# A change to a kernel

A Trainium2 kernel in raw Bass. Each change is traced through the code before it is run; then its result is given, and at the end why.

## The kernel

This version passes the check below. Parts that the changes do not touch are left out, as marked.

~~~python
import concourse.bass as bass
# ... lines 2 to 8 stand in the diff
    x_t: bass.AP,
    w_pack: bass.AP,
    a_nat: bass.AP,
    b_nat: bass.AP,
    b1: bass.AP,
    ids: bass.AP,
    kinds_g: bass.AP,
    out: bass.AP,
    sizes,
):
    fp32 = mybir.dt.float32
    bf16 = mybir.dt.bfloat16
    f32r = mybir.dt.float32r
    i32 = mybir.dt.int32
    ALU = mybir.AluOpType
    ACT = mybir.ActivationFunctionType
    B, S, D, L, R, A = sizes
    P = 128
    NS = S // P
    ND = D // P
# ... lines 29 to 35 stand in the diff
    K = TH + 2
    F0 = 64
    M = 128
    DZ = D + 2
    NEG = -1e30
    BIG = 1e38
    LOG2E = 1.4426950408889634
    ROUND = 12582912.0
    LN2_HI = 0.693359375
    LN2_LO = -2.12194440e-4
# ... lines 46 to 52 stand in the diff
    ONE_TWO = struct.unpack("<f", struct.pack("<I", 0x3F803F80))[0]
    NUDGE_TWO = struct.unpack("<f", struct.pack("<I", 0x38B538B5))[0]
    ctx = ExitStack()
    with ctx:
        def sb(name, shape, dt=fp32):
            return ctx.enter_context(nc.sbuf_tensor(name, shape, dt))
        def sem(name):
            return ctx.enter_context(nc.semaphore(name))
        x1 = sb("x1", [P, B, NS, DZ])
        xT = sb("xT", [P, RING, ND, S])
# ... lines 63 to 70 stand in the diff
        b_in = sb("b_in", [K, L * D])
        wall = sb("wall", [P, L, ND, M])
        wsel = sb("wsel", [P, V, ND, M])
        hB = sb("hB", [K, L * D], f32r)
        rB = sb("rB", [K, L * D])
        wallB = sb("wallB", [P, L, D], f32r)
        strip = sb("strip", [P, G - 2 + P])
        mask = sb("mask", [P, NT, NS, S], bf16)
        ident = sb("ident", [P, P])
        identb = sb("identb", [P, P], bf16)
        ones = sb("ones", [P, P])
        spare = sb("spare", [P, 1])
        own = sb("own", [L * R, L])
        fold = sb("fold", [L * R, L, A])
        biasL = sb("biasL", [L + 1, M])
        hot = sb("hot", [L + 1, 2, B])
        bias = sb("bias", [P, B])
        ids_i = sb("ids_i", [L, 2, B], i32)
        ids_f = sb("ids_f", [L, 2, B])
        part = sb("part", [P, 1])
        low = sb("low", [F0, 1])
        sign = sb("sign", [F0, 1])
        tab = sb("tab", [L, S])
        tab_j = sb("tab_j", [L, S])
        tab_a = sb("tab_a", [L, 1])
        tab_b = sb("tab_b", [L, 1])
        forbidden = sb("forbidden", [G, NT])
        rounds = sb("rounds", [G, 2])
        cnt = sb("cnt", [P, B, NS])
        kindr_i = sb("kindr_i", [G, NG], i32)
        kindr = sb("kindr", [G, NG])
# ... lines 102 to 115 stand in the diff
        rz = sb("rz", [P, 2, NS])
        lB = w_in[:, 0:ND * L * R].rearrange("p (c k) -> p c k", c=ND)
        at = ND * L * R
        w1 = w_in[:, at:at + ND * A].rearrange("p (c a) -> p c a", c=ND)
        at += ND * A
        lAT = w_in[:, at:at + L * ND * R].rearrange("p (l c r) -> p l c r", l=L, c=ND)
        at += L * ND * R
        embT = w_in[:, at:at + ND * L].rearrange("p (c l) -> p c l", c=ND)
        at += ND * L
        v2 = w_in[:, at:at + 1]
# ... lines 126 to 129 left out
        score_ps = [bank[6], bank[7]]
        turn_ps = bank[6]
        arg_ps = [bank[0], bank[1]]
# ... lines 133 to 135 left out
        b_loaded = sem("b_loaded")
# ... lines 137 to 158 left out
        hB_ready = sem("hB_ready")
        rB_ready = sem("rB_ready")
        wallB_ready = sem("wallB_ready")
# ... lines 162 to 165 left out
        th_ready = sem("th_ready")
        tanh_ready = sem("tanh_ready")
        t_ready = sem("t_ready")
        lora_done = sem("lora_done")
        scored = sem("scored")
        x1_ready = sem("x1_ready")
        carried = sem("carried")
        x1_pool = sem("x1_pool")
        row = sem("row")
        n_link = sem("n_link")
# ... lines 176 to 188 stand in the diff
        yl_ready = sem("yl_ready")
        pooled = sem("pooled")
        z_ready = sem("z_ready")
        r_ready = sem("r_ready")
# ... lines 193 to 202 stand in the diff
            else:
                eng.wait_ge(x1_ready, b - pool_adds(b) + 1)
        def wait_x1(eng, b):
            if on_pool(b):
                eng.wait_ge(x1_pool, pool_adds(b) + 1)
            else:
                eng.wait_ge(x1_ready, b - pool_adds(b) + 1)
        @block.sync
        def _(sp):
            def load_xT(b, n):
                if b >= RING:
                    sp.wait_ge(projected, b + n - RING)
                sp.dma_start(xT[:, b % RING:b % RING + n, :, :], x_t[:, b:b + n, :, :]
                             ).then_inc(xT_loaded[b // 2 % (RING // 2)], 16)
            def load_x(b):
                sp.dma_start(x1[:, b:b + 2, :, 0:D].rearrange("p b c d -> p (b c) d"),
                             x_n[:, b:b + 2, :, :].rearrange("p b c d -> p (b c) d")
                             ).then_inc(x_loaded[b // 2], 16)
# ... lines 221 to 231 stand in the diff
            load_xT(2, 2)
            load_x(0)
            for b in range(4, B, 2):
                load_xT(b, 2)
# ... lines 236 to 250 stand in the diff
            for k in range(V):
                sp.wait_ge(stored[k], 16 * (B // V + (k == (B - 1) % V)))
        @block.gpsimd
        def _(pool):
            done = [0]
            def const(ins):
                done[0] += 1
                ins.then_inc(consts, 1)
                pool.wait_ge(consts, done[0])
            const(nc.gpsimd.memset(ones[:], 1.0))
            nc.gpsimd.affine_select(out=ident[:], in_=ones[:], compare_op=ALU.is_equal, fill=0.0, base=0,
                                    pattern=[[-1, P]], channel_multiplier=1).then_inc(ident_ready, 1)
            const(nc.gpsimd.affine_select(out=own[:], in_=ones[0:L * R, 0:L], compare_op=ALU.is_ge, fill=0.0, base=0,
# ... lines 264 to 268 left out
            nc.gpsimd.memset(strip[:], 0.0).then_inc(strip_clear, 1)
# ... lines 270 to 273 left out
            const(nc.gpsimd.memset(low[:], 0.0))
            for k, (of_a, of_b) in enumerate(((1.0, 1.0), (-1.0, float(S)))):
                for dst, value in ((tab_a, of_a), (tab_b, of_b)):
                    ins = nc.gpsimd.affine_select(out=dst[:], in_=dst[:], compare_op=ALU.not_equal, fill=value, base=-k,
                                                  pattern=[[0, 1]], channel_multiplier=1)
                const(ins)
            nc.gpsimd.tensor_scalar(tab[:], tab_j[:], tab_a[:], tab_b[:], ALU.mult, ALU.add).then_inc(tab_ready, 1)
            nc.gpsimd.affine_select(out=low[:], in_=low[:], compare_op=ALU.not_equal, fill=1.0, base=-(K - 1),
                                    pattern=[[0, 1]], channel_multiplier=1)
            const(nc.gpsimd.affine_select(out=sign[:], in_=ones[0:F0, 0:1], compare_op=ALU.is_ge, fill=0.0, base=-R,
                                          pattern=[[0, 1]], channel_multiplier=1))
            const(nc.gpsimd.affine_select(out=sign[:], in_=sign[:], compare_op=ALU.is_ge, fill=0.0, base=2 * R - 1,
                                          pattern=[[0, 1]], channel_multiplier=-1))
            const(nc.gpsimd.tensor_tensor(low[:], low[:], sign[:], ALU.add))
            nc.gpsimd.tensor_scalar(sign[:], low[:], -2.0, 1.0, ALU.mult, ALU.add).then_inc(signs_ready, 1)
            nc.gpsimd.memset(x1[:, 0:B // 2, :, D:DZ], 1.0)
            nc.gpsimd.memset(x1[:, B // 2:B, :, D:DZ], 1.0).then_inc(tails_ready, 1)
            for t, value in ((0, 1.0), (1, 0.0), (2, 2.0)):
                nc.gpsimd.memset(forbidden[:, t:t + 1], value)
            nc.gpsimd.memset(rounds[:, 0:1], ROUND)
            nc.gpsimd.memset(rounds[:, 1:2], -ROUND).then_inc(tails_ready, 1)
            def language(b):
                return pool.value_load(ids_i[0:1, 0, b:b + 1], min_val=0, max_val=L - 1)
            def select(b, lang):
                if b >= V:
                    pool.wait_ge(projected, b - V + 1)
                nc.gpsimd.tensor_copy(wsel[:, b % V, :, :], wall[:, bass.ds(lang, 1), :, :].rearrange("p a c n -> p (a c) n")
# ... lines 301 to 314 stand in the diff
                nc.gpsimd.affine_select(out=mask[:, t, c, :], in_=mask[:, t, c, :], compare_op=compare, fill=NEG,
                                        base=base, pattern=[[step, S]], channel_multiplier=-step).then_inc(mask_ready, 1)
            def add_lora(b):
                k = pool_adds(b)
                pool.wait_ge(carried, k + 1)
                pool.wait_ge(x_loaded[b // 2], 16)
                nc.gpsimd.tensor_tensor(x1[:, b, :, 0:D], carry[:, k % 2, :].rearrange("p (c d) -> p c d", c=NS), x1[:, b, :, 0:D],
                                        ALU.add).then_inc(x1_pool, 1)
            pool.wait_ge(ids_loaded, 16)
            first = language(0)
            pool.wait_ge(wall_ready, 3)
# ... lines 326 to 335 stand in the diff
                if b == 9:
                    nc.gpsimd.affine_select(out=identb[:], in_=ones[:], compare_op=ALU.is_equal, fill=0.0, base=0,
                                            pattern=[[-1, P]], channel_multiplier=1).then_inc(ident_ready, 1)
                if b == 10:
                    nc.gpsimd.memset(mask[:].rearrange("p t c n -> p (t c n)").bitcast(fp32), NUDGE_TWO).then_inc(mask_ready, 1)
                    pool.wait_ge(mask_ready, 1)
                if 11 <= b < 11 + NT * NS:
# ... lines 343 to 352 stand in the diff
        def _(pe):
            def language(b):
                return pe.value_load(ids_i[0:1, 0, b:b + 1], min_val=0, max_val=L - 1)
            def kind_of(b):
                return pe.value_load(ids_i[0:1, 1, b:b + 1], min_val=0, max_val=NT - 1)
            def project(b):
                if b % 2 == 0:
                    pe.wait_ge(xT_loaded[b // 2 % (RING // 2)], 16 * (b // RING + 1))
                pe.wait_ge(w_selected, b + 1)
                if b >= 3:
                    pe.wait_ge(tanh_ready, b - 2)
                    pe.wait_ge(t_ready, b - 2)
                for c in range(ND):
                    last = nc.tensor.matmul(proj_ps[b % 3][:, 0:S], wsel[:, b % V, c, :], xT[:, b % RING, c, :],
                                            start=(c == 0), stop=(c == ND - 1))
                last.then_inc(projected, 1)
            def expand(b, lang):
                pe.wait_ge(t_ready, b + 1)
                if b >= 3:
                    wait_bank(pe, b - 3)
                for s in range(NS):
                    last = nc.tensor.matmul(lora_ps[b % 3][:, s * D:(s + 1) * D], tT[:, b % V, s * P:(s + 1) * P],
                                            wallB[:, bass.ds(lang, 1), :].rearrange("p a n -> p (a n)"), start=True, stop=True)
# ... lines 376 to 395 stand in the diff
                    pe.wait_ge(t_ready, B - 2)
                    pe.wait_ge(tanh_ready, B - 2)
                if b == 1:
                    wait_bank(pe, B - 3)
                if b >= 2:
                    pe.wait_ge(q_ready, b - 1)
                nc.tensor.matmul(arg_ps[b % 2][:, :], identb[:],
# ... lines 403 to 410 stand in the diff
                pe.wait_ge(yl_ready, b + 1)
                if b == 0:
                    pe.wait_ge(tanh_ready, B)
                    pe.wait_ge(t_ready, B)
                if b == 1:
                    wait_bank(pe, B - 1)
                if FREED_BY[b] is not None:
                    pe.wait_ge(o_ready, FREED_BY[b] + 1)
                elif SLOTS[b] == 2:
                    pe.wait_ge(f_ready, 2)
                    pe.wait_ge(g_ready, 2)
                for j in range(NS):
# ... lines 423 to 429 stand in the diff
            pe.wait_ge(w_loaded, 16)
            for c in range(ND):
                last = nc.tensor.matmul(bank[0][0:L * R, 0:A], lB[:, c, :], w1[:, c, :], start=(c == 0), stop=(c == ND - 1))
            last.then_inc(G_done, 1)
            for c in range(ND):
                last = nc.tensor.matmul(bank[1][0:L, 0:A], embT[:, c, :], w1[:, c, :], start=(c == 0), stop=(c == ND - 1))
            last.then_inc(bias_mm, 1)
            pe.wait_ge(a_loaded, 16)
            pe.wait_ge(G_ready, 1)
# ... lines 439 to 445 left out
            for c in range(NS):
                last = nc.tensor.matmul(bank[1][:, 192 + c * B:192 + (c + 1) * B], tab[0:NT, c * P:(c + 1) * P], hot[0:NT, 1, :],
                                        start=True, stop=True)
            last.then_inc(bias_mm, 1)
# ... lines 450 to 452 left out
            for b in range(B - 1):
                project(b)
                if B - 7 <= b < B - 4:
                    langs.append(language(b + 4))
                elif B - 4 <= b < B - 2:
                    kinds.append(kind_of(b - B + 4))
                if b == 2:
                    pe.wait_ge(wallB_ready, 1)
                    pe.wait_ge(tT_ones, 1)
                if b >= 2:
# ... lines 463 to 469 stand in the diff
            score(B - 3)
            argument(0, kinds[0])
            expand(B - 2, langs[1])
            score(B - 1)
            expand(B - 1, langs[2])
            argument(1, kinds[1])
            for b in range(B):
# ... lines 477 to 483 stand in the diff
            act.dma_start(a_in[:], a_nat).then_inc(a_loaded, 16)
            act.dma_start(b_in[:], b_nat).then_inc(b_loaded, 16)
            act.wait_ge(consts, 1)
            nc.scalar.activation(spare[:], ones[:, 0:1], ACT.Tanh)
            act.wait_ge(bias_in, 1)
            act.dma_start(biasL[L:L + 1, F0:F0 + A], b1).then_inc(b1_loaded, 16)
            act.dma_start(kindr_i[:], kinds_g).then_inc(kinds_loaded, 16)
            act.wait_ge(w_loaded, 16)
            for k in range(REP):
                last = nc.scalar.copy(wall[:, :, :, k * R:(k + 1) * R], lAT)
            last.then_inc(wall_ready, 1)
# ... lines 495 to 501 stand in the diff
            act.wait_ge(bias_mm, 2)
            nc.scalar.copy(bias[:], bank[1][:, 128:128 + B]).then_inc(bias_ready, 1)
            nc.scalar.copy(cnt[:].rearrange("p b c -> p c b"), bank[1][:, 192:192 + NS * B].rearrange("p (c b) -> p c b", c=NS)
                           ).then_inc(bias_ready, 1)
            act.wait_ge(bias_ready, 1)
            act.wait_ge(tT_ones, 1)
            act.wait_ge(tails_ready, 3)
            def high_t(b):
                act.wait_ge(projected, b + 1)
                if b >= V:
                    act.wait_ge(lora_done, b - V + 1)
                nc.scalar.copy(tT[0:TH, b % V, :], proj_ps[b % 3][0:TH, 0:S]).then_inc(th_ready, 1)
            def squash(b):
                if b >= 2 * V:
                    act.wait_ge(scored, b // 2 * 2 - 2 * V + 2)
                h = b % 2
# ... lines 518 to 543 stand in the diff
                if b >= V:
                    act.wait_ge(pooled, b - V + 1)
                nc.scalar.activation(q[:, b % V, :, :].rearrange("p c n -> p (c n)"), arg_ps[b % 2][:], ACT.Exp, scale=LN2
                                     ).then_inc(q_ready, 1)
            def take(b):
                k = pool_adds(b)
                act.wait_ge(lora_done, b + 1)
                if k >= 2:
                    act.wait_ge(x1_pool, k - 1)
                nc.scalar.copy(carry[:, k % 2, :], lora_ps[b % 3][:]).then_inc(carried, 1)
            for b in range(B):
                high_t(b)
# ... lines 556 to 582 stand in the diff
            def link(ins):
                linked[0] += 1
                ins.then_inc(link_d, 1)
                dve.wait_ge(link_d, linked[0])
            nc.vector.memset(biasL[:], 0.0).then_inc(bias_in, 1)
            link(nc.vector.memset(hot[:], 1.0))
            nc.vector.memset(pre[:, :, 0:1], -BIG)
            nc.vector.memset(suf[:, :, S:S + 1], -BIG)
            nc.vector.memset(tT[:].bitcast(fp32), 1.0).then_inc(tT_ones, 1)
            nc.vector.memset(wallB[:].bitcast(fp32), 0.0).then_inc(rB_ready, 1)
            dve.wait_ge(G_done, 1)
            dve.wait_ge(ident_ready, 3)
            nc.vector.tensor_tensor(fold[:], bank[0][0:L * R, 0:A].rearrange("p (l a) -> p l a", l=1).to_broadcast([L * R, L, A]),
                                    own[:].rearrange("p (l a) -> p l a", a=1).to_broadcast([L * R, L, A]), ALU.mult
                                    ).then_inc(G_ready, 1)
            dve.wait_ge(ids_loaded, 16)
            link(nc.vector.tensor_copy(ids_f[:], ids_i[:]))
            nc.vector.tensor_scalar(hot[0:L, :, :], ids_f[:], part[0:L, :], None, ALU.is_equal)
            dve.wait_ge(bias_mm, 1)
            nc.vector.tensor_copy(biasL[0:L, F0:F0 + A], bank[1][0:L, 0:A]).then_inc(bias_in, 1)
            for c in range(ND):
                dve.wait_ge(folded, c + 1)
                if c == 0:
                    dve.wait_ge(tails_ready, 1)
                nc.vector.tensor_tensor(wall[:, :, c, F0:F0 + A], bank[2 + c][:, 0:L * A].rearrange("p (l a) -> p l a", l=L),
                                        w1[:, c:c + 1, :].to_broadcast([P, L, A]), ALU.add).then_inc(wall_ready, 1)
            dve.wait_ge(b_loaded, 16)
            dve.wait_ge(signs_ready, 1)
            nc.vector.tensor_scalar(rB[:], b_in[:], low[0:K, :], None, ALU.mult).then_inc(rB_ready, 1)
            dve.wait_ge(hB_ready, 1)
            dve.wait_ge(rB_ready, 2)
            nc.vector.scalar_tensor_tensor(wallB[0:K, :, :].rearrange("p l d -> p (l d)"), hB[:].bitcast(fp32),
                                           sign[0:K, :], rB[:], ALU.mult, ALU.add).then_inc(wallB_ready, 1)
            def low_t(b):
                dve.wait_ge(th_ready, b + 1)
                nc.vector.tensor_tensor(tT[TL:TH, b % V, :], proj_ps[b % 3][TL:TH, 0:S], tT[TL:TH, b % V, :].bitcast(fp32),
                                        ALU.subtract).then_inc(t_ready, 1)
            def add_lora(b):
                dve.wait_ge(x_loaded[b // 2], 16)
                dve.wait_ge(lora_done, b + 1)
                nc.vector.tensor_tensor(x1[:, b, :, 0:D], lora_ps[b % 3][:].rearrange("p (c d) -> p c d", c=NS),
                                        x1[:, b, :, 0:D], ALU.add).then_inc(x1_ready, 1)
            def caps(n):
                if n == 0:
                    dve.wait_ge(kinds_loaded, 16)
                    dve.wait_ge(tails_ready, 3)
                    link(nc.vector.tensor_copy(kindr[:], kindr_i[:]))
                elif n == 1:
                    link(nc.vector.tensor_tensor(cap[:], kindr[:].rearrange("p (t g) -> p t g", t=1).to_broadcast([G, NT, NG]),
                                                 forbidden[:].rearrange("p (t g) -> p t g", g=1).to_broadcast([G, NT, NG]),
                                                 ALU.is_equal))
# ... lines 634 to 671 stand in the diff
            dve.wait_ge(tT_ones, 1)
            for b in range(B):
# ... lines 674 to 692 stand in the diff
                    dve.wait_ge(stored[b % V], 16 * (b // V))
                for j in range(NS):
                    last = nc.vector.scalar_tensor_tensor(o[:, b % V, j, :], pool_ps[SLOTS[b]][:, j, 0:D], rz[:, b % 2, j:j + 1],
                                                          x1[:, b, j, 0:D], ALU.mult, ALU.add)
                    if j == NS - 1 or b == B - 1:
                        last.then_inc(o_ready, 1)
# ... lines 699 to 708 stand in the diff
                if SLOTS[b] < SLOTS[b + 1]:
                    z_ps = psum[:, 2 + 2 * SLOTS[b]:6 + 2 * SLOTS[b], D]
                    ins = nc.vector.tensor_tensor(zc[:].rearrange("p b c -> p (b c)"), z_ps,
                                                  cnt[:, b:b + 2, :].rearrange("p b c -> p (b c)"), ALU.mult)
                else:
# ... lines 714 to 735 stand in the diff
            for b in range(B - 2, B):
                k += 1
                output(b, k)
_NAMES = ['x', 'itok_B_0_2', 'itok_B_0_3', 'L0_cond_lora_A', 'L0_cond_lora_B', 'L0_cond_lang_embed',
          'L1_cond_W1', 'L1_cond_b1', 'L1_cond_v']
def laid_out(inputs, np):
    x, kind, lang, lA, lB, emb, w1, b1, v = (np.asarray(inputs[n]) for n in _NAMES)
    B, S, D = x.shape
    L, R, _ = lA.shape
    A = w1.shape[1]
    P = 128
    ND = D // P
    arrays = {
        "x_n": x.reshape(B, S // P, P, D).transpose(2, 0, 1, 3),
        "x_t": x.reshape(B, S, ND, P).transpose(3, 0, 2, 1),
        "w_pack": np.concatenate([
            lB.reshape(L, ND, P, R).transpose(2, 1, 0, 3).reshape(P, -1),
            w1.reshape(ND, P, A).transpose(1, 0, 2).reshape(P, -1),
            lA.reshape(L, R, ND, P).transpose(3, 0, 2, 1).reshape(P, -1),
            emb.reshape(L, ND, P).transpose(2, 1, 0).reshape(P, -1),
            np.concatenate([v, v]).reshape(P, 1),
        ], axis=1),
        "a_nat": lA.reshape(L * R, D),
        "b_nat": np.concatenate([lB.transpose(2, 0, 1).reshape(R, L * D)] * 3 + [emb.reshape(1, L * D)] * 2
# ... lines 760 to 766 stand in the diff
    import numpy as _np
    import concourse.bacc as _bacc
    from concourse import mybir as _mybir
    from concourse.bass_utils import run_bass_kernel_spmd as _run
    nc = _bacc.Bacc("TRN2", target_bir_lowering=False, num_devices=1)
    arrays, sizes = laid_out(inputs, _np)
    B, S, D = sizes[:3]
    args = [nc.dram_tensor(f"in_{k}", a.shape, _mybir.dt.from_np(a.dtype), kind="ExternalInput").ap() for k, a in arrays.items()]
    out = nc.dram_tensor("out", (128, B, S // 128, D), _mybir.dt.float32, kind="ExternalOutput").ap()
# ... lines 776 to 778 left out
    return _np.ascontiguousarray(y.transpose(1, 2, 0, 3).reshape(B, S, D))
~~~

## The check

Each version is built for the chip and then run in the instruction-level simulator with its race detector on. The run must end, and the outputs must be finite and agree with the reference within bounds. A version can fail by a data race, a semaphore race, a deadlock, NaN or inf, wrong values, a read of memory that it has not written, or a refusal by the build. The simulator fills memory that was never written with NaN and refuses most reads of bytes that still belong to an earlier tile.

## Change 1, to the kernel above

~~~diff
--- before.py
+++ after.py
@@ -2,7 +2,10 @@
 from concourse import mybir
 from contextlib import ExitStack
 import struct
-G = 16
+SIZE = (8, 24)
+FIRST = (0, 8)
+G = max(SIZE)
+MOVED = 8
 def lora_prompt_pool_kernel(
     nc: bass.Bass,
     x_n: bass.AP,
@@ -29,7 +32,9 @@
     NT = 3
     V = 4
     RING = 8
-    NG = B // G
+    NG = len(SIZE)
+    NR = 16
+    VY = 8
     REP = 3
     TL = (REP - 1) * R
     TH = REP * R
@@ -46,7 +51,8 @@
     LN2 = 0.6931471805599453
     NUDGE = 6e-5 / LN2
     R0 = 10
-    LAST_ON_POOL = 24
+    LEAD = 4
+    ON_POOL = [b for b in range(B) if b % 2 == 1 and b < 16 or b % 8 == 3 and b >= 16]
     SLOTS = [b % 2 if b < R0 else (b - R0) % 3 for b in range(B)]
     FREED_BY = [max([a for a in range(b) if SLOTS[a] == SLOTS[b]], default=None) for b in range(B)]
     MINUS_TWO = struct.unpack("<f", struct.pack("<I", 0xBF80BF80))[0]
@@ -63,8 +69,8 @@
         tanh = sb("tanh", [2 * A, V, S])
         tT = sb("tT", [P, V, S], f32r)
         q = sb("q", [P, V, NS, S], f32r)
-        yh = sb("yh", [P, V, NS, DZ], f32r)
-        yl = sb("yl", [P, V, NS, DZ], f32r)
+        yh = sb("yh", [P, VY, NS, DZ], f32r)
+        yl = sb("yl", [P, VY, NS, DZ], f32r)
         o = sb("o", [P, V, NS, D])
         w_in = sb("w_in", [P, ND * L * R + ND * A + L * ND * R + ND * L + 1])
         a_in = sb("a_in", [L * R, D])
@@ -102,14 +108,16 @@
         cap = sb("cap", [G, NT, NG])
         n_row = sb("n_row", [G, NG, S])
         f_row = sb("f_row", [G, NG, S])
+        s_row = sb("s_row", [G, S])
+        l_row = sb("l_row", [G, S])
         g_row = sb("g_row", [G, NG, S])
         pre = sb("pre", [G, NG, S + 1])
         suf = sb("suf", [G, NG, S + 1])
         m_row = sb("m_row", [G, NG, 2, S])
         n_part = sb("n_part", [G, NG, 2, S], bf16)
         m_part = sb("m_part", [G, NG, 2, S], bf16)
-        n_arg = sb("n_arg", [P, G, S], bf16)
-        m_arg = sb("m_arg", [P, G, S], bf16)
+        n_arg = sb("n_arg", [P, NR, S], bf16)
+        m_arg = sb("m_arg", [P, NR, S], bf16)
         g_col = sb("g_col", [P, NG, NS, G])
         zc = sb("zc", [P, 2, NS])
         carry = sb("carry", [P, 2, NS * D])
@@ -176,13 +184,15 @@
         n_whole = sem("n_whole")
         m_whole = sem("m_whole")
         parts_link = sem("parts_link")
+        s_copied = sem("s_copied")
+        rest_link = sem("rest_link")
         f_ready = sem("f_ready")
         g_row_ready = sem("g_row_ready")
         g_turned = sem("g_turned")
         g_ready = sem("g_ready")
         n_ready = sem("n_ready")
         m_ready = sem("m_ready")
-        moved = [sem(f"moved{k}") for k in range(3)]
+        moved = [sem(f"moved{k}") for k in range(B // MOVED)]
         arg_ready = sem("arg_ready")
         q_ready = sem("q_ready")
         yh_ready = sem("yh_ready")
@@ -193,10 +203,14 @@
         o_ready = sem("o_ready")
         stored = [sem(f"stored{k}") for k in range(V)]
         block = ctx.enter_context(nc.Block())
+        def group(b):
+            return 1 if b >= FIRST[1] else 0
+        def local(b):
+            return b - FIRST[group(b)]
         def on_pool(b):
-            return b % 2 == 1 and b < LAST_ON_POOL
+            return b in ON_POOL
         def pool_adds(b):
-            return min(b, LAST_ON_POOL) // 2
+            return len([a for a in ON_POOL if a < b])
         def wait_bank(eng, b):
             if on_pool(b):
                 eng.wait_ge(carried, pool_adds(b) + 1)
@@ -221,11 +235,12 @@
             def store(b):
                 sp.wait_ge(o_ready, b + 1)
                 sp.dma_start(out[:, b, :, :], o[:, b % V, :, :]).then_inc(stored[b % V], 16)
-            def move(ready, part_of, g, dst, p0, first, rows, arrived):
+            def move(ready, part_of, b, dst, p0):
+                g = group(b)
                 sp.wait_ge(ready, g + 1)
                 for k in range(2):
-                    sp.dma_start(dst[p0 + k:p0 + k + 1, first:first + rows, :], part_of[first:first + rows, g, k, :]
-                                 ).then_inc(moved[arrived], 16)
+                    sp.dma_start(dst[p0 + k:p0 + k + 1, b % NR:b % NR + MOVED, :],
+                                 part_of[local(b):local(b) + MOVED, g, k, :]).then_inc(moved[b // MOVED], 16)
             sp.dma_start(w_in[:], w_pack).then_inc(w_loaded, 16)
             sp.dma_start(ids_i[:], ids).then_inc(ids_loaded, 16)
             load_xT(0, 2)
@@ -236,15 +251,18 @@
                 load_x(b - 2)
             load_x(B - 2)
             sp.wait_ge(arg_clear, 7)
-            move(n_ready, n_part, 0, n_arg, 0, 0, G, 0)
-            move(m_ready, m_part, 0, m_arg, 2, 0, G, 0)
+            move(n_ready, n_part, 0, n_arg, 0)
+            move(m_ready, m_part, 0, m_arg, 2)
             for b in range(B - 1):
                 store(b)
-                if b == G // 2 - 1 or b == G - 1:
-                    first = 0 if b < G // 2 else G // 2
-                    sp.wait_ge(arg_ready, first + G // 2)
-                    move(n_ready, n_part, 1, n_arg, 0, first, G // 2, 1 + 2 * first // G)
-                    move(m_ready, m_part, 1, m_arg, 2, first, G // 2, 1 + 2 * first // G)
+                if b == 0:
+                    move(n_ready, n_part, MOVED, n_arg, 0)
+                if b == 2:
+                    move(m_ready, m_part, MOVED, m_arg, 2)
+                if b in (MOVED - 1, 2 * MOVED - 1):
+                    sp.wait_ge(arg_ready, b + 1)
+                    move(n_ready, n_part, b + 1 + MOVED, n_arg, 0)
+                    move(m_ready, m_part, b + 1 + MOVED, m_arg, 2)
             for j in range(NS):
                 sp.wait_ge(o_ready, B + j)
                 sp.dma_start(out[:, B - 1, j, :], o[:, (B - 1) % V, j, :]).then_inc(stored[(B - 1) % V], 16)
@@ -301,14 +319,25 @@
                                       ).then_inc(w_selected, 1)
             def n_parts(g):
                 pool.wait_ge(n_whole, g + 1)
-                nc.gpsimd.tensor_copy(n_part[:, g, 0, :], n_row[:, g, :]).then_inc(parts_link, 1)
+                of = slice(0, SIZE[g])
+                nc.gpsimd.tensor_copy(n_part[of, g, 0, :], n_row[of, g, :]).then_inc(parts_link, 1)
                 pool.wait_ge(parts_link, 2 * g + 1)
-                nc.gpsimd.tensor_tensor(n_part[:, g, 1, :], n_row[:, g, :], n_part[:, g, 0, :], ALU.subtract).then_inc(n_ready, 1)
+                nc.gpsimd.tensor_tensor(n_part[of, g, 1, :], n_row[of, g, :], n_part[of, g, 0, :], ALU.subtract).then_inc(n_ready, 1)
+            def rest(g):
+                pool.wait_ge(s_copied, 1)
+                of = slice(0, SIZE[g])
+                nc.gpsimd.tensor_scalar(f_row[of, g, :], n_row[of, g, :], -LN2_HI, None, ALU.mult).then_inc(rest_link, 1)
+                pool.wait_ge(rest_link, 1)
+                nc.gpsimd.tensor_tensor(f_row[of, g, :], f_row[of, g, :], s_row[of, :], ALU.add).then_inc(rest_link, 1)
+                nc.gpsimd.tensor_scalar(l_row[of, :], n_row[of, g, :], -LN2_LO, None, ALU.mult).then_inc(rest_link, 1)
+                pool.wait_ge(rest_link, 3)
+                nc.gpsimd.tensor_tensor(f_row[of, g, :], f_row[of, g, :], l_row[of, :], ALU.add).then_inc(f_ready, 1)
             def m_parts(g):
                 pool.wait_ge(m_whole, g + 1)
-                nc.gpsimd.tensor_copy(m_part[:, g, 0, :], m_row[:, g, 1, :]).then_inc(parts_link, 1)
+                of = slice(0, SIZE[g])
+                nc.gpsimd.tensor_copy(m_part[of, g, 0, :], m_row[of, g, 1, :]).then_inc(parts_link, 1)
                 pool.wait_ge(parts_link, 2 * g + 2)
-                nc.gpsimd.tensor_tensor(m_part[:, g, 1, :], m_row[:, g, 1, :], m_part[:, g, 0, :], ALU.subtract).then_inc(m_ready, 1)
+                nc.gpsimd.tensor_tensor(m_part[of, g, 1, :], m_row[of, g, 1, :], m_part[of, g, 0, :], ALU.subtract).then_inc(m_ready, 1)
             def mask_part(n):
                 c, t = n // NT, n % NT
                 compare, base, step = ((ALU.is_ge, -c * P, 1), (ALU.is_ge, c * P, -1), (ALU.not_equal, c * P, -1))[t]
@@ -326,10 +355,10 @@
             for b in range(B):
                 select(b, first if b == 0 else language(b))
                 if 2 <= b < 6:
-                    part_of = slice((b - 2) * (G // 4), (b - 1) * (G // 4))
+                    part_of = slice((b - 2) * (NR // 4), (b - 1) * (NR // 4))
                     nc.gpsimd.memset(n_arg[:, part_of, :].rearrange("p g n -> p (g n)").bitcast(fp32), MINUS_TWO).then_inc(arg_clear, 1)
                 if 6 <= b < 9:
-                    part_of = ((0, 5), (5, 10), (10, G))[b - 6]
+                    part_of = ((0, 5), (5, 10), (10, NR))[b - 6]
                     pool.wait_ge(arg_zero, 1)
                     nc.gpsimd.memset(m_arg[0:2, part_of[0]:part_of[1], :].rearrange("p g n -> p (g n)").bitcast(fp32), ONE_TWO
                                      ).then_inc(arg_clear, 1)
@@ -343,10 +372,11 @@
                     mask_part(b - 11)
                 if b >= 8 and on_pool(b - 7):
                     add_lora(b - 7)
-                if b == G + 7:
+                if b == 18:
                     n_parts(0)
-                if b == G + 14:
+                if b == 20:
                     m_parts(0)
+            rest(1)
             n_parts(1)
             m_parts(1)
         @block.tensor
@@ -376,20 +406,21 @@
                 last.then_inc(lora_done, 1)
             def score(b):
                 pe.wait_ge(tanh_ready, b + 1)
-                k = b // 2 % (G // 2)
-                nc.tensor.matmul(score_ps[b // G][:, 0:S], strip[:, G - 2 - 2 * k:G - 2 - 2 * k + P], tanh[:, b // 2 % V, :],
-                                 start=(k == 0), stop=(k == G // 2 - 1)).then_inc(scored, 2)
+                g, k = group(b), local(b) // 2
+                nc.tensor.matmul(score_ps[g][:, 0:S], strip[:, G - 2 - 2 * k:G - 2 - 2 * k + P], tanh[:, b // 2 % V, :],
+                                 start=(k == 0), stop=(k == SIZE[g] // 2 - 1)).then_inc(scored, 2)
             def keep_warm(n):
                 for _ in range(n):
                     nc.tensor.matmul(bank[7][:, 0:P], ones[:], ones[:], start=True, stop=True)
             def turn_g(g):
                 pe.wait_ge(g_row_ready, g + 1)
+                n = SIZE[g]
                 for s in range(NS):
-                    last = nc.tensor.transpose(turn_ps[:, s * G:(s + 1) * G], g_row[:, g, s * P:(s + 1) * P], ident[0:G, 0:G])
+                    last = nc.tensor.transpose(turn_ps[:, s * n:(s + 1) * n], g_row[0:n, g, s * P:(s + 1) * P], ident[0:n, 0:n])
                 last.then_inc(g_turned, 1)
             def argument(b, kind):
-                if b in (0, G, G + G // 2):
-                    pe.wait_ge(moved[(0, G, G + G // 2).index(b)], 64)
+                if b % MOVED == 0:
+                    pe.wait_ge(moved[b // MOVED], 64)
                 if b == 0:
                     pe.wait_ge(mask_ready, 1 + NT * NS)
                     pe.wait_ge(ident_ready, 4)
@@ -403,8 +434,8 @@
                                  mask[:, bass.ds(kind, 1), :, :].rearrange("p a c n -> p (a c n)"),
                                  start=True, stop=False)
                 for s in range(NS):
-                    last = nc.tensor.matmul(arg_ps[b % 2][:, s * S:(s + 1) * S], n_arg[:, b % G, s * P:(s + 1) * P],
-                                            m_arg[:, b % G, :], start=False, stop=(s == NS - 1))
+                    last = nc.tensor.matmul(arg_ps[b % 2][:, s * S:(s + 1) * S], n_arg[:, b % NR, s * P:(s + 1) * P],
+                                            m_arg[:, b % NR, :], start=False, stop=(s == NS - 1))
                 last.then_inc(arg_ready, 1)
             def pool_rows(b):
                 pe.wait_ge(q_ready, b + 1)
@@ -423,7 +454,7 @@
                     for s in range(NS):
                         for k, part_y in enumerate((yh, yl)):
                             last = nc.tensor.matmul(pool_ps[SLOTS[b]][:, j, 0:DZ], q[:, b % V, s, j * P:(j + 1) * P],
-                                                    part_y[:, b % V, s, :], start=(s + k == 0), stop=(s + k == NS))
+                                                    part_y[:, b % VY, s, :], start=(s + k == 0), stop=(s + k == NS))
                 last.then_inc(pooled, 1)
             pe.wait_ge(consts, 1)
             keep_warm(5)
@@ -463,7 +494,7 @@
                     expand(b - 2, language(b - 2))
                 if b >= 3 and b % 2 == 1:
                     score(b - 2)
-                if b == G + 7:
+                if b == 15:
                     turn_g(0)
             project(B - 1)
             expand(B - 3, langs[0])
@@ -477,7 +508,7 @@
                 pool_rows(b)
                 if b + 2 < B:
                     argument(b + 2, kind_of(b + 2))
-                if b == 4:
+                if b == 2:
                     turn_g(1)
         @block.scalar
         def _(act):
@@ -495,7 +526,7 @@
             act.wait_ge(strip_clear, 1)
             for h in range(2):
                 nc.scalar.copy(strip[h * A:(h + 1) * A, G - 2 + h:G - 1 + h], v2[h * A:(h + 1) * A, :]).then_inc(strip_ready, 1)
-            nc.scalar.activation(m_arg[:].rearrange("p g n -> p (g n)").bitcast(fp32), ones[:, 0:1].to_broadcast([P, G * S // 2]),
+            nc.scalar.activation(m_arg[:].rearrange("p g n -> p (g n)").bitcast(fp32), ones[:, 0:1].to_broadcast([P, NR * S // 2]),
                                  ACT.Copy, scale=0.0).then_inc(arg_zero, 1)
             act.wait_ge(b_loaded, 16)
             nc.scalar.copy(hB[:], b_in[:]).then_inc(hB_ready, 1)
@@ -518,26 +549,30 @@
                 nc.scalar.activation(tanh[h * A:(h + 1) * A, b // 2 % V, :], proj_ps[b % 3][F0:F0 + A, 0:S], ACT.Tanh,
                                      bias=bias[F0:F0 + A, b:b + 1]).then_inc(tanh_ready, 1)
             def whole(g):
-                act.wait_ge(scored, (g + 1) * G)
-                nc.scalar.activation(n_row[:, g, :], score_ps[g][0:G, 0:S], ACT.Identity, bias=rounds[:, 0:1], scale=LOG2E
+                act.wait_ge(scored, FIRST[g] + SIZE[g])
+                of = slice(0, SIZE[g])
+                nc.scalar.activation(n_row[of, g, :], score_ps[g][of, 0:S], ACT.Identity, bias=rounds[of, 0:1], scale=LOG2E
                                      ).then_inc(n_link, 1)
+                if g == 1:
+                    nc.scalar.copy(s_row[of, :], score_ps[g][of, 0:S]).then_inc(s_copied, 1)
                 act.wait_ge(n_link, g + 1)
-                nc.scalar.activation(n_row[:, g, :], n_row[:, g, :], ACT.Identity, bias=rounds[:, 1:2]).then_inc(n_whole, 1)
+                nc.scalar.activation(n_row[of, g, :], n_row[of, g, :], ACT.Identity, bias=rounds[of, 1:2]).then_inc(n_whole, 1)
             def grow(g):
                 act.wait_ge(f_ready, g + 1)
-                nc.scalar.activation(g_row[:, g, :], f_row[:, g, :], ACT.Exp).then_inc(g_row_ready, 1)
+                nc.scalar.activation(g_row[0:SIZE[g], g, :], f_row[0:SIZE[g], g, :], ACT.Exp).then_inc(g_row_ready, 1)
             def column(g):
                 act.wait_ge(g_turned, g + 1)
-                nc.scalar.copy(g_col[:, g, :, :].rearrange("p c b -> p (c b)"), turn_ps[:, 0:NS * G]).then_inc(g_ready, 1)
+                n = SIZE[g]
+                nc.scalar.copy(g_col[:, g, :, 0:n], turn_ps[:, 0:NS * n].rearrange("p (c b) -> p c b", c=NS)).then_inc(g_ready, 1)
             def high_y(b):
-                if b % G == 0:
-                    act.wait_ge(g_ready, b // G + 1)
+                if b in FIRST:
+                    act.wait_ge(g_ready, group(b) + 1)
                 wait_x1(act, b)
-                if b >= V:
-                    act.wait_ge(pooled, b - V + 1)
+                if b >= VY:
+                    act.wait_ge(pooled, b - VY + 1)
                 for s in range(NS):
-                    last = nc.scalar.activation(yh[:, b % V, s, :], x1[:, b, s, :], ACT.Copy,
-                                                scale=g_col[:, b // G, s, b % G:b % G + 1])
+                    last = nc.scalar.activation(yh[:, b % VY, s, :], x1[:, b, s, :], ACT.Copy,
+                                                scale=g_col[:, group(b), s, local(b):local(b) + 1])
                 last.then_inc(yh_ready, 1)
             def powers(b):
                 act.wait_ge(arg_ready, b + 1)
@@ -556,27 +591,26 @@
                 squash(b)
                 if b >= 3 and on_pool(b - 3):
                     take(b - 3)
-                if b == G + 2:
+                if b == 10:
                     whole(0)
-                if b == G + 6:
+                if b == 14:
                     grow(0)
-                if b == G + 8:
+                if b == 16:
                     column(0)
-                if b >= G + 9 and b % 2 == 1 and b < B - 1:
-                    high_y((b - G - 9) // 2)
+                if b >= 17 and b % 2 == 1:
+                    high_y((b - 17) // 2)
             powers(0)
             powers(1)
-            high_y(3)
             whole(1)
             for b in range(B):
                 if b + 2 < B:
                     powers(b + 2)
-                if b + 4 < B:
-                    high_y(b + 4)
-                if b == 3:
+                if b == 1:
                     grow(1)
-                if b == 5:
+                if b == 2:
                     column(1)
+                if b >= 2 and b + 6 < B:
+                    high_y(b + 6)
         @block.vector
         def _(dve):
             linked = [0]
@@ -634,38 +668,41 @@
                 else:
                     link(nc.vector.tensor_scalar(cap[:], cap[:], -2 * BIG, BIG, ALU.mult, ALU.add))
             def fraction(g, n):
+                of = slice(0, SIZE[g])
                 if n == 0:
                     dve.wait_ge(n_whole, g + 1)
-                    nc.vector.scalar_tensor_tensor(f_row[:, g, :], n_row[:, g, :], -LN2_HI, score_ps[g][0:G, 0:S],
+                    nc.vector.scalar_tensor_tensor(f_row[of, g, :], n_row[of, g, :], -LN2_HI, score_ps[g][of, 0:S],
                                                    ALU.mult, ALU.add).then_inc(row, 1)
                 else:
-                    dve.wait_ge(row, 4 * g + 1)
-                    nc.vector.scalar_tensor_tensor(f_row[:, g, :], n_row[:, g, :], -LN2_LO, f_row[:, g, :], ALU.mult, ALU.add
+                    dve.wait_ge(row, 1)
+                    nc.vector.scalar_tensor_tensor(f_row[of, g, :], n_row[of, g, :], -LN2_LO, f_row[of, g, :], ALU.mult, ALU.add
                                                    ).then_inc(f_ready, 1)
             def maximum(g, n):
-                n_g = n_row[:, g, :]
+                z, of = SIZE[g], slice(0, SIZE[g])
+                n_g = n_row[of, g, :]
                 if n == 0:
-                    nc.vector.tensor_tensor_scan(pre[:, g, 1:S + 1], n_g, cap[:, 0, g:g + 1].to_broadcast([G, S]), -BIG,
+                    dve.wait_ge(n_whole, g + 1)
+                    nc.vector.tensor_tensor_scan(pre[of, g, 1:S + 1], n_g, cap[of, 0, g:g + 1].to_broadcast([z, S]), -BIG,
                                                  ALU.max, ALU.min).then_inc(row, 1)
                 elif n == 1:
-                    nc.vector.tensor_tensor_scan(suf[:, g, S - 1::-1], n_row[:, g, ::-1], cap[:, 1, g:g + 1].to_broadcast([G, S]),
+                    nc.vector.tensor_tensor_scan(suf[of, g, S - 1::-1], n_row[of, g, ::-1], cap[of, 1, g:g + 1].to_broadcast([z, S]),
                                                  -BIG, ALU.max, ALU.min).then_inc(row, 1)
                 elif n == 2:
-                    dve.wait_ge(row, 4 * g + 3)
-                    nc.vector.tensor_tensor(m_row[:, g, 0, :], pre[:, g, 0:S], suf[:, g, 1:S + 1], ALU.max).then_inc(row, 1)
+                    dve.wait_ge(row, 3 * g + 3)
+                    nc.vector.tensor_tensor(m_row[of, g, 0, :], pre[of, g, 0:S], suf[of, g, 1:S + 1], ALU.max).then_inc(row, 1)
                 else:
-                    dve.wait_ge(row, 4 * g + 4)
-                    nc.vector.scalar_tensor_tensor(m_row[:, g, 1, :], n_g, cap[:, 2, g:g + 1], m_row[:, g, 0, :],
+                    dve.wait_ge(row, 3 * g + 4)
+                    nc.vector.scalar_tensor_tensor(m_row[of, g, 1, :], n_g, cap[of, 2, g:g + 1], m_row[of, g, 0, :],
                                                    ALU.min, ALU.max).then_inc(m_whole, 1)
             def low_y(b, s):
                 if b >= B:
                     return
                 if s == 0:
                     dve.wait_ge(yh_ready, b + 1)
-                    if b >= V:
-                        dve.wait_ge(pooled, b - V + 1)
-                ins = nc.vector.scalar_tensor_tensor(yl[:, b % V, s, :], x1[:, b, s, :],
-                                                     g_col[:, b // G, s, b % G:b % G + 1], yh[:, b % V, s, :].bitcast(fp32),
+                    if b >= VY:
+                        dve.wait_ge(pooled, b - VY + 1)
+                ins = nc.vector.scalar_tensor_tensor(yl[:, b % VY, s, :], x1[:, b, s, :],
+                                                     g_col[:, group(b), s, local(b):local(b) + 1], yh[:, b % VY, s, :].bitcast(fp32),
                                                      ALU.mult, ALU.subtract)
                 if s == NS - 1:
                     ins.then_inc(yl_ready, 1)
@@ -674,19 +711,17 @@
                 low_t(b)
                 if 4 <= b < 7:
                     caps(b - 4)
-                if b in (G + 4, G + 5):
-                    fraction(0, b - G - 4)
-                if G + 6 <= b < G + 10:
-                    maximum(0, b - G - 6)
-                if b in (G + 11, G + 13):
+                if b in (12, 13):
+                    fraction(0, b - 12)
+                if 14 <= b < 18:
+                    maximum(0, b - 14)
+                if b >= 19 and b % 2 == 1:
                     for s in range(NS):
-                        low_y((b - G - 11) // 2, s)
+                        low_y((b - 19) // 2, s)
                 if b >= 2 and not on_pool(b - 2):
                     add_lora(b - 2)
             add_lora(B - 2)
             add_lora(B - 1)
-            for s in range(NS):
-                low_y(2, s)
             def divide(b, k):
                 dve.wait_ge(r_ready, k)
                 if b >= V:
@@ -699,10 +734,12 @@
             def output(b, k):
                 dve.wait_ge(pooled, b + 1)
                 nc.vector.tensor_tensor(zc[:, b % 2, :], pool_ps[SLOTS[b]][:, :, D], cnt[:, b, :], ALU.mult).then_inc(z_ready, 1)
-                low_y(b + 3, 0)
+                if b + LEAD >= FIRST[1]:
+                    low_y(b + LEAD, 0)
                 dve.wait_ge(z_ready, k)
                 nc.vector.reciprocal(rz[:, b % 2, :], zc[:, b % 2, :]).then_inc(r_ready, 1)
-                low_y(b + 3, 1)
+                if b + LEAD >= FIRST[1]:
+                    low_y(b + LEAD, 1)
                 divide(b, k)
             def output_pair(b, k):
                 dve.wait_ge(pooled, b + 2)
@@ -714,22 +751,23 @@
                     for a in (b, b + 1):
                         ins = nc.vector.tensor_tensor(zc[:, a % 2, :], pool_ps[SLOTS[a]][:, :, D], cnt[:, a, :], ALU.mult)
                 ins.then_inc(z_ready, 1)
-                low_y(b + 3, 0)
+                low_y(b + LEAD, 0)
                 dve.wait_ge(z_ready, k)
                 nc.vector.reciprocal(rz[:], zc[:]).then_inc(r_ready, 1)
-                low_y(b + 3, 1)
+                low_y(b + LEAD, 1)
                 divide(b, k)
                 divide(b + 1, k)
                 for s in range(NS):
-                    low_y(b + 4, s)
+                    low_y(b + LEAD + 1, s)
             k = 0
             for b in range(R0):
+                if b == 1:
+                    for s in range(NS):
+                        low_y(FIRST[1] - 1, s)
                 k += 1
                 output(b, k)
-                if b in (1, 2):
-                    fraction(1, b - 1)
-                if 2 <= b < 6:
-                    maximum(1, b - 2)
+                if b < 4:
+                    maximum(1, b)
             for b in range(R0, B - 2, 2):
                 k += 1
                 output_pair(b, k)
@@ -760,7 +798,7 @@
                                 , axis=0),
         "b1": b1.reshape(1, A),
         "ids": np.broadcast_to(np.stack([lang, kind]), (L, 2, B)),
-        "kinds_g": kind.reshape(B // G, G).T,
+        "kinds_g": np.stack([np.resize(kind[f:f + n], G) for f, n in zip(FIRST, SIZE)], axis=1),
     }
     return {k: np.ascontiguousarray(a) for k, a in arrays.items()}, (B, S, D, L, R, A)
 def kernel(**inputs):
~~~

### Trace

1. The diff, hunk by hunk.
   - Constants: `SIZE = (8, 24)`, `FIRST = (0, 8)`, `G` = 24, `MOVED = 8`, `NG` = 2, `NR = 16`, `VY = 8`, `LEAD = 4`. `ON_POOL` replaces `LAST_ON_POOL`.
   - Buffers: `yh` and `yl` grow to 8 slots. `s_row` and `l_row` are new. `n_arg` and `m_arg` use `NR`.
   - Semaphores: `s_copied` and `rest_link` are new, and `moved` has `B // MOVED` members. The helpers `group` and `local` are new, and `pool_adds` is rewritten.
   - Sync: `move` copies 8 rows at a time, at four places.
   - Pool: the part copies are cut to `SIZE[g]`, `rest(g)` is new, and `n_parts(0)`/`m_parts(0)` sit at b = 18 and 20.
   - PE: `score`, `turn_g`, `argument` and `pool_rows` are re-indexed. The turns move to b = 15 and b = 2.
   - ACT: `whole` gains the copy to `s_row`. `grow`, `column` and `high_y` are rescheduled.
   - DVE: `fraction(1, ...)` goes away. The `row` waits of `maximum` change from `4 * g` to `3 * g`, and the `low_y` lead changes.
   - Host: `kinds_g` is built by group.

2. Sizes. `SIZE` sums to 32 and the old kernel used two groups of 16, so B = 32. With `lora_ps` and `arg_ps` each filling a bank of 512 fp32, NS = 2 and S = D = 256 fit. `moved` has 4 members.

3. Does the score strip still place each row? `strip` has 24 - 2 + 128 = 150 columns, and `v2` goes into columns 22 and 23. For b = 1, k = 0 and the slice is 22:150, so the nonzero columns give output partitions 0 and 1. For b = 9, local is 1 and k = 0 with `start`. For b = 31, local is 23, k = 11, and the slice is 0:128, giving rows 22 and 23 with `stop`. Group 0 stops at k = 3 (b = 7). The indices hold, with group 0 in bank 6 and group 1 in bank 7.

4. Is bank 6 free for `turn_g(0)`? PE waits `g_row_ready` 1, which ACT gives after `f_ready` 1, which DVE gives after both steps of `fraction(0, ...)`. The first of these steps reads bank 6. The ACT read of `score_ps[0]` comes before `n_whole` 1, on which DVE waited. The chain closes this.

5. `row` counts. Group 0 increments once in `fraction(0,0)` and three times in `maximum` steps 0 to 2: total 4. Step 2 waits 3 and step 3 waits 4. Group 1 adds steps 0 and 1 for 5 and 6, and `3 * g + 3` = 6. Step 2 makes 7 and step 3 waits 7. The counts agree.

6. Moves. `argument(0)`, (8), (16) and (24) wait on `moved[0]` to `moved[3]` for 64: two calls of two DMAs at 16 each. Batch 16 reuses rows 0:8 after `arg_ready` 8, and batch 24 reuses rows 8:16 after `arg_ready` 16. In the source, `local(16)` = 8 and `local(24)` = 16, so rows 8:16 and 16:24 of 24 are in range.

7. The new Pool work `rest(1)`. It begins `pool.wait_ge(s_copied, 1)` and then reads `n_row[of, g, :]` in `tensor_scalar(f_row[of, g, :], n_row[of, g, :], -LN2_HI, ...)`. Who writes these bytes? ACT in `whole(1)`:
   - first activation, `n_row[of, 1, :]` from bank 7 with +ROUND, `n_link`;
   - `nc.scalar.copy(s_row...)`, `s_copied`;
   - wait `n_link` 2;
   - second activation, `n_row[of, 1, :]` in place with -ROUND, `n_whole`.
   
   The `s_copied` increment belongs to the instruction before the second activation. Does some other Pool wait cover `n_whole` 2? `n_parts(0)` waits `n_whole` 1, at b = 18. `m_parts(0)` waits `m_whole` 1. After the loop the order is `rest(1)`, `n_parts(1)`, `m_parts(1)`, and `n_whole` 2 is first waited in `n_parts(1)`, after all of `rest(1)`. The selects wait on `projected` only, and a PE increment does not cover the later ACT write.

8. Does ACT hold the write back for Pool? Its only wait there is `n_link` 2, its own increment. So the second activation's write of partitions 0:24 of `n_row` group 1 and the Pool read of the same bytes have no order in either direction. The Trainium skill's architecture page says engines run in parallel and synchronise only through semaphores. Pool can be parked at `s_copied`, so the two accesses start close together. The second read, for `l_row`, follows `rest_link` 1 and has no `n_whole` wait either. If the first read wins, it takes values with ROUND still added.

9. `s_row` itself: its writer is ACT, and its reader follows `s_copied`. `l_row` is written before `rest_link` 3, and that wait needs all three increments. `f_row` is read by `grow(1)` after `f_ready` 2. These close.

10. The carried adds. `ON_POOL` is 1, 3, ..., 15, then 19 and 27: ten entries. Pool issues `add_lora(b - 7)` for b up to 31, thus b - 7 up to 24. That gives 1 to 15 (eight) and 19: nine increments of `x1_pool`. Is 27 added elsewhere? DVE skips it by `not on_pool(b - 2)`, and nothing follows the Pool loop except `rest` and the parts. ACT does `take(27)` at b = 30, which needs only `x1_pool` 8.
    `high_y(27)` comes at b = 21 in the last ACT loop (21 + 6). It calls `wait_x1`, which needs `pool_adds(27) + 1` = 10. The count stops at 9, so ACT would stay there for good.

11. The y ring: `high_y(8)` at b = 2 waits `pooled` 1 with slot 0 reused, which fits 8 slots. In the projection loop the high parts run for odd b from 17 to 31, batches 0 to 7. The low parts reach 6 there and 7 before output 1. PE's `pool_rows(7)` needs `yl_ready` 8, met in time.

12. Weighing. Two faults stand. The unordered pair on `n_row` group 1 arises when ACT runs `whole(1)`, before `pool_rows` has gone through its batches. The missing tenth `x1_pool` stops ACT only at loop trip 21, much later. Both are present on every schedule, since no semaphore orders the pair. The race detector should meet the `n_row` accesses first. The forecast is a data race, with a hang behind it if the detector reported only at the end.

Verdict before the run: it fails with a data race (chance of passing: 2 in 100).

### Result

The version was refused by the build.

~~~text
AssertionError: ran out of SBUF while allocating tensor m_arg (dt.bfloat16[128, 16, 256]); need 8192B, have 6784B (base=222560, top=229344)
  line 814, in kernel: lora_prompt_pool_kernel(nc, *args, out, sizes)
  line 120, in lora_prompt_pool_kernel: m_arg = sb("m_arg", [P, NR, S], bf16)
  line 64, in sb: return ctx.enter_context(nc.sbuf_tensor(name, shape, dt))
~~~

## Trying a fix

The build stops at `m_arg`: it needs 8192 B per partition and 6784 B remain. `VY = 8` sets this off: four more slots of 2064 B in each of `yh` and `yl` add 16512 B, and `s_row` and `l_row` add 2048 B. `g_col`, `zc`, `carry` and `rz` still follow, about 4.5 KiB, so about 6 KiB is missing. Eight slots serve the new schedule, so a repair should reuse dead bytes. `b_in` and `rB` are dead once `wallB` is built: `f_row` and `l_row` fit in the first, `m_row` in the second, returning 7168 B. `rB` gets a wait on `wallB_ready`. Two faults behind this are mended too: step 7's missing `n_whole` wait, and step 10's missing add of batch 27.

~~~diff
--- before.py
+++ after.py
@@ -108,11 +108,11 @@
         cap = sb("cap", [G, NT, NG])
         n_row = sb("n_row", [G, NG, S])
-        f_row = sb("f_row", [G, NG, S])
+        f_row = b_in[0:G, 0:NG * S].rearrange("p (g s) -> p g s", g=NG)
         s_row = sb("s_row", [G, S])
-        l_row = sb("l_row", [G, S])
+        l_row = b_in[0:G, NG * S:(NG + 1) * S]
         g_row = sb("g_row", [G, NG, S])
         pre = sb("pre", [G, NG, S + 1])
         suf = sb("suf", [G, NG, S + 1])
-        m_row = sb("m_row", [G, NG, 2, S])
+        m_row = rB[0:G, 0:NG * 2 * S].rearrange("p (g k s) -> p g k s", g=NG, k=2)
         n_part = sb("n_part", [G, NG, 2, S], bf16)
         m_part = sb("m_part", [G, NG, 2, S], bf16)
@@ -326,4 +326,5 @@
             def rest(g):
                 pool.wait_ge(s_copied, 1)
+                pool.wait_ge(n_whole, g + 1)
                 of = slice(0, SIZE[g])
                 nc.gpsimd.tensor_scalar(f_row[of, g, :], n_row[of, g, :], -LN2_HI, None, ALU.mult).then_inc(rest_link, 1)
@@ -377,4 +378,7 @@
                 if b == 20:
                     m_parts(0)
+            for b in range(B - 7, B):
+                if on_pool(b):
+                    add_lora(b)
             rest(1)
             n_parts(1)
@@ -708,4 +712,5 @@
                     ins.then_inc(yl_ready, 1)
             dve.wait_ge(tT_ones, 1)
+            dve.wait_ge(wallB_ready, 1)
             for b in range(B):
                 low_t(b)
~~~

The printed remainder, 12736 B with 32-byte padding, less 7168 B fits in 6784 B. The Vector engine has waited for every use of `b_in` before `fraction`, and `m_whole` carries that order to Pool; the added wait covers `rB`. `x1_pool` now reaches ten and `rest(1)` follows the second write of `n_row`. The risks are the width `L * D`, which must reach 1024 columns, a left-out line that uses these buffers, and an untraced ordering fault. Chance of passing: 77 in 100.

The patched version passed the check.

The build now fits `m_arg` and all that follows it, so `L * D` reaches the 1024 columns of `m_row`. The patch cures the shortage and keeps `VY = 8`; it was not run on a chip. No run tested the `n_whole` wait, the add of batch 27 or the `wallB_ready` wait alone. The last one holds the Vector engine before its loop, although it could stand before `maximum(0, 2)`, the first writer of `m_row`.

## Why change 1 failed

The deciding rule is capacity per partition: every `sb` tensor stays allocated until the `ExitStack` closes, so dead setup buffers keep their bytes unless later tensors are views of them. The Trainium skill's page "SBUF — State Buffer" gives 224 KiB active and about 208 KiB after the DMA scratch. Before the change, four slots in `yh` and `yl` kept the total below that.

On a chip. The build refuses this version, so no program exists and nothing reaches a chip.

The trace in hindsight. Step 2 stopped short: its sizes are right, but it tested only PSUM banks ("filling a bank of 512 fp32"), and no step added up SBUF, although step 1 had noted "`yh` and `yl` grow to 8 slots". It was assumed that the growth had room.

The shapes nearly settle it. S = D = 256, `tanh` filling 128 rows gives A = 64, and R = 16 makes `TL` 32. L is not printed, but the patched version builds with a 1024-column view of `rB`, so L is at least 4. With L = 4 the tensors before `m_arg` sum to about 205690 bytes. `m_arg` brings that to about 213880, above the page's about 208 KiB, and about 4512 bytes were still to come. A larger L only adds to this.

The race of steps 7 and 8 (`s_copied` precedes the second write of `n_row`) and the missing tenth `x1_pool` of step 10 hold on the printed lines. The build stopped before either could be run, and the patched version mends both, so no run showed them. The ranking in step 12 failed because a build refusal comes before either.

To carry over. When a change enlarges or adds SBUF tensors, as `VY = 8` does for `yh` and `yl`, sum every allocation in bytes per partition against the SBUF page's usable size before tracing any semaphore.
